# A change to a kernel

A Trainium2 kernel in raw Bass. Each change is traced through the code before it is run; then its result is given, and at the end why.

## The inputs

The reference program's inputs, by name, type and shape:

~~~text
x: float32 [1250, 512]
src: int32 [41250]
dst: int32 [41250]
edge_attr_4: float32 [41250, 4]
edge_attr_8: float32 [41250, 8]
L0_gnn_W_up0: float32 [128, 128]
L0_gnn_W_up1: float32 [128, 128]
L0_gnn_W_mlp1: float32 [8, 64]
L0_gnn_W_mlp2: float32 [64, 64]
L0_gnn_W_mlp3: float32 [64, 64]
L0_gnn_W_mlp4: float32 [64, 512]
L0_gnn_W_out0: float32 [256, 128]
L0_gnn_W_out1: float32 [256, 128]
L0_mix_Wq: float32 [512, 512]
L0_mix_bq: float32 [512]
L0_mix_Wk: float32 [512, 512]
L0_mix_bk: float32 [512]
L0_mix_Wv: float32 [512, 512]
L0_mix_bv: float32 [512]
L0_mix_Wl: float32 [512, 512]
L0_mix_bl: float32 [512]
L0_ffn_ln_g: float32 [512]
L0_ffn_ln_b: float32 [512]
L0_ffn_w_r: float32 [8, 512]
L0_ffn_b_r: float32 [8]
L0_ffn_W1: float32 [8, 512, 2048]
L0_ffn_b1: float32 [8, 2048]
L0_ffn_W2: float32 [8, 2048, 512]
L0_ffn_b2: float32 [8, 512]
L1_gnn_W1: float32 [512, 1024]
L1_gnn_b1: float32 [1024]
L1_gnn_W2: float32 [1024, 512]
L1_gnn_b2: float32 [512]
L1_mix_w_qkv: float32 [512, 1536]
L1_mix_w_out: float32 [512, 512]
L1_mix_b_out: float32 [512]
L1_mix_ln_scale: float32 [512]
L1_ffn_router_w: float32 [11, 512]
L1_ffn_W1: float32 [6, 512, 341]
L1_ffn_b1: float32 [6, 341]
L1_ffn_W2: float32 [6, 341, 512]
L1_ffn_b2: float32 [6, 512]
~~~

## The kernel

This version passes the check below. Parts that the changes do not touch are left out, as marked.

~~~python
import math
from contextlib import ExitStack
import concourse.bass as bass
from concourse import mybir
P = 128
F32 = mybir.dt.float32
BF16 = mybir.dt.bfloat16
F16 = mybir.dt.float16
F32R = mybir.dt.float32r
I32 = mybir.dt.int32
ALU = mybir.AluOpType
ACT = mybir.ActivationFunctionType
AX_X = mybir.AxisListType.X
# ... lines 14 to 31 left out
def graph_block_kernel(nc, A, out):
    N, D = A["x"].shape
    E = A["src"].shape[0]
    NT = -(-N // P)
    NP = NT * P
    C = D // P
# ... lines 38 to 45 left out
    RING = 2
# ... lines 47 to 66 left out
    def rows(t):
        return min(P, N - t * P)
    ctx = ExitStack()
    with ctx:
        def sb(name, shape, dt=F32):
            return ctx.enter_context(nc.sbuf_tensor(name, shape, dt))
        def sem(name):
            return ctx.enter_context(nc.semaphore(name))
# ... lines 75 to 83 left out
        table = sb("table", [P, NP])
        iota_nodes = table[:, 0:NP // 2].bitcast(F16)
        assert NP <= 2048
# ... lines 87 to 89 left out
        def over(name, at, shape):
            with ExitStack() as overlay:
                if at:
                    overlay.enter_context(nc.sbuf_tensor(f"ahead_of_{name}", [P, at], F32R))
                return overlay.enter_context(nc.sbuf_tensor(name, shape, F32R))
        H1 = A["L1_gnn_b1"].shape[0]
        HC = H1 // P
        ah_lo = over("ah_lo", 0, [P, C, NP])
        h1_hi, h1_lo = over("h1_hi", 0, [P, 2, HC, P]), over("h1_lo", 2 * HC * P, [P, 2, HC, P])
        x_rows = sb("x_rows", [P, NT, D])
        HID_SLOTS = 4
        with ExitStack() as overlay:
            hid_hi, hid_lo = [overlay.enter_context(nc.sbuf_tensor(f"hid_{part}", [P, HID_SLOTS, P], F32R)) for part in ("hi", "lo")]
            overlay.enter_context(nc.sbuf_tensor("hid_full", [P, HID_SLOTS * P], F32R))
            w2_hi_third = overlay.enter_context(nc.sbuf_tensor("w2_hi_third", [P, D], F32R))
            overlay.enter_context(nc.sbuf_tensor("tile_and_gates", [P, C * NP - 5 * D], F32R))
            w2_lo_third = overlay.enter_context(nc.sbuf_tensor("w2_lo_third", [P, D], F32R))
        with ExitStack() as overlay:
            z_lo = overlay.enter_context(nc.sbuf_tensor("z_lo", [P, NT, D], F32R))
        xn_hi = over("xn_hi", 0, [P, C, NP])
        q_lo = xn_hi
        xn_T = sb("xn_T", [P, C, NP])
        stats = sb("stats", [P, NT, 6])
        meanvar = sb("meanvar", [P, NT, 2])
        rstd = sb("rstd", [P, NT])
# ... lines 115 to 128 stand in the diff
        q_hi = ah_hi
        w_v_hi = over("w_v_hi", NT * D, [P, C, D])
        m5_lo = w_v_hi
        K_HI = (NT + 2) * D
        w_k_hi_next = over("w_k_hi_next", K_HI, [P, 2, C, P])
        XN_LO = NT * (NP - D)
        xn_lo = over("xn_lo", XN_LO, [P, C, NP])
        gw1_lo = over("gw1_lo", GW1, [P, C, H1])
        gw2_hi = over("gw2_hi", GW1, [P, HC, D])
        gw2_lo_first = over("gw2_lo_first", GW2, [P, GW2_FIRST, D])
        gw2_lo_next = over("gw2_lo_next", NT * D, [P, HC - 1 - GW2_FIRST, D])
        with ExitStack() as overlay:
            z2_hi = overlay.enter_context(nc.sbuf_tensor("z2_hi", [P, NT, D], F32R))
        big_b = sb("big_b", [P, NT * NP])
        ln_rows = big_a[:, 0:NT * D].rearrange("p (t d) -> p t d", d=D)
        sender_rows = big_a[:, NT * D:2 * NT * D].rearrange("p (t d) -> p t d", d=D)
        msg_rows = big_b[:, 0:NT * QUANTITIES * MUL].rearrange("p (t d) -> p t d", d=QUANTITIES * MUL)
        msg_first = xn_T[:, :, :].rearrange("p c n -> p (c n)")[:, 2 * D:2 * D + MSG_FIRST * QUANTITIES * MUL]\
            .rearrange("p (t d) -> p t d", d=QUANTITIES * MUL)
        with ExitStack() as overlay:
            def sb_r(name, shape):
                return overlay.enter_context(nc.sbuf_tensor(name, shape, F32R))
# ... lines 151 to 156 left out
        with ExitStack() as overlay:
            overlay.enter_context(nc.sbuf_tensor("ahead_of_z", [P, NT * D], F32R))
            z_hi = overlay.enter_context(nc.sbuf_tensor("z_hi", [P, NT, D], F32R))
        with ExitStack() as overlay:
            z2_rest = overlay.enter_context(nc.sbuf_tensor("z2_rest", [P, HC, NP], F32R))
        w_qk_lo = over("w_qk_lo", 0, [P, C, 2 * D])
        w_k_hi_first = over("w_k_hi_first", 2 * C * D, [P, 2, C, P])
        w_q_hi = over("w_q_hi", (HC - C) * NP, [P, C, D])
        m5_hi = over("m5_hi", 4 * C * D, [P, C, D])
# ... lines 166 to 168 left out
        spare_a, spare_b = big_a[:, 2 * NT * D:], big_b[:, 2 * NT * D:]
        w_rows = {"Wk": weight(big_b, 3), "Wv": weight(big_b, 4), "Wl": weight(wide, 1), "Wq": weight(big_a[:, NT * D:], 0)}
        w_T = {"Wk": weight(wide, 3), "Wv": weight(wide, 4), "Wl": weight(spare_a, 0)}
        m2, m3 = weight(big_a, 0), weight(big_a, 1)
        gram, gram_k = weight(big_b, 3), weight(big_b, 4)
        row_sum = wide[:, C * D:C * D + D]
        u_row = wide[0:1, C * D + D:C * D + 2 * D]
        col_sum = spare_a[:, C * D:C * D + C]
        gw2_lo_last = over("gw2_lo_last", 0, [P, 1, D])
        mix_bias = sb("mix_bias", [P, D])
# ... lines 179 to 189 stand in the diff
        PER_ROW = EPAD // P
        FULL_ROWS, REST = E // PER_ROW, E % PER_ROW
        assert PER_ROW == GROUP_COLS * GROUP and REST
        edge_y = spare_b[:, 0:PER_ROW * Y]
        class Space:
            def __init__(self, region):
                self.region, self.used = region, 0
            def take(self, n):
                self.used += n
                assert self.used <= self.region.shape[-1]
                return self.region[:, self.used - n:self.used]
        span_space = Space(big_b[:, 0:NT * D])
# ... lines 202 to 215 left out
        table_space = Space(table[:, NP // 2:])
# ... lines 217 to 222 left out
        mlp_space2 = Space(big_b[:, RING * 4 * TURN_UNITS * P:3 * C * D])
# ... lines 224 to 294 left out
        loads = {}
# ... lines 296 to 337 left out
        EX = A["L0_ffn_w_r"].shape[0]
# ... lines 339 to 375 left out
        tile_tests = late_dst.take(EX * NT).rearrange("p (a b) -> p a b", b=NT)
# ... lines 377 to 394 left out
        def grid(region, a, b, k):
            return region[:, a:a + b * k].rearrange("p (a k) -> p a k", k=k)
# ... lines 397 to 413 left out
        tile_T = grid(xn_flat, FC * P + D, C, P)
# ... lines 415 to 417 left out
        second_rows = [big_b[:, t * D:(t + 1) * D] for t in range(NT)]
        xn2_rows = grid(wide, 0, NT, D)
        ah_rows = grid(big_b, NT * D, 2, D)
        gw1 = grid(big_b, GW1, C, H1)
        h1_T = grid(wide, 0, HC, NP)
        gw2 = [grid(big_b, GW2 + i * D, 1, D) for i in range(GW2_FIRST)]
        gw2 += [grid(big_b, NT * D + i * D, 1, D) for i in range(HC - 1 - GW2_FIRST)] + [grid(mix_bias, 0, 1, D)]
# ... lines 425 to 428 left out
        conv_out = grid(big_b, NT * D, 2, D)
        w_qk = grid(wide, 0, C, 2 * D)
        w_v = grid(big_a, 2 * NT * D, C, D)
        assert C * 2 * D <= (HC - C) * NP
        w_att = grid(wide, 3 * C * D, C, D)
        w_k_hi = [part[:, a, :, :] for part in (w_k_hi_first, w_k_hi_next) for a in range(2)]
        ek_T = grid(big_b, 0, C, NP)
        ek_rows = grid(big_b, XN_LO, NT, D)
        XN_PIECES = [slice(t * P, min(t + 2, NT) * P) for t in range(0, NT, 2)]
        q_rows = grid(big_a, 0, NT, D)
        att_rows = q_rows
        m5_biased = b_row["bl"][:, :]
        vx_rows = grid(big_a, NT * D, NT, D)
# ... lines 442 to 444 left out
        k_scale = late.take(C)
        q_max = late.take(HEADS)
        q_sum = late.take(2 * HEADS).rearrange("p (a h) -> p a h", a=2)
# ... lines 448 to 464 stand in the diff
        route_f = late.take(8)[0:1, :]
        route_coef = late.take(2 * PARTS)[0:1, :].rearrange("p (a b) -> p a b", b=PARTS)
        part_weights = late_src.take(SE * PARTS)[0:1, :].rearrange("p (a b) -> p a b", b=PARTS)
        part_prod = late.take(SE * PARTS)[0:1, :].rearrange("p (a b) -> p a b", b=PARTS)
        expert_w = late.take(2 * SE)[0:1, :].rearrange("p (a b) -> p a b", b=SE)
        expert_w_all = late.take(SE)
        expert_w_col = late.take(1)[0:SE, :]
        hidden_id = sb("hidden_id", [P, SC])
        past = late_dst.take((SE + 1) * SC).rearrange("p (a b) -> p a b", b=SC)
        hidden_w = late.take(SC)
        def hidden_rows(j):
            return min(P, SE * SF - j * P)
# ... lines 477 to 501 left out
        def hi_order():
# ... lines 503 to 509 left out
            yield from [("m5", c) for c in range(C)]
            yield from [("qT", t) for t in range(NT)]
        hi_no = {key: i + 1 for i, key in enumerate(hi_order())}
        lo_no = {key: i + 1 for i, key in enumerate(lo_order())}
# ... lines 514 to 516 left out
        ring.plan([("ctxT",)] + [("m5", c) for c in range(C)])
        ring.plan([("qT", t) for t in range(NT)] + [("att", t) for t in range(NT)])
        shift_no = {}
        for step in range(NT + 4):
            for key in (("att", step - 1), ("last", step - 4)):
                if 0 <= key[1] < NT:
                    shift_no[key] = len(shift_no) + 1
# ... lines 524 to 530 stand in the diff
            for j in range(SC):
                yield ("up", 0, j)
                if j == SC // 4:
                    yield ("route",)
                if j == 3 * SC // 4:
                    yield from [("expert_w",), ("b2_mix",)]
            for g in range(1, TG_N + 1):
                for j in range(SC):
                    if g < TG_N:
                        yield ("up", g, j)
                    yield ("down", g - 1, j)
        def next_chunk(g, j):
            return (g, j + 1) if j + 1 < SC else (g + 1, 0) if g + 1 < TG_N else None
        ring.plan([key for key in ffn_order() if key[0] != "down"], hidden_banks)
        for g, turn in enumerate(TURN_TILES):
            ring.plan([("down", t) for t in turn], result_banks[2 * (g % 2):2 * (g % 2) + 2])
        for n in ("routers", "router_bias", "biases", "expert_b2", "adj_T",
                  "gw1", "gw2_last", "w_qk", "w_v", "w_att", "b_out", "sw1", "sw2"):
# ... lines 549 to 588 left out
        mean_ready = sem("mean_ready")
        last_scale_ready = sem("last_scale_ready")
        att_moved = sem("att_moved")
        route_exp = sem("route_exp")
# ... lines 593 to 598 stand in the diff
        def partitions(n, largest):
            if n == 0:
                yield ()
            for part in range(min(n, largest), 0, -1):
                for rest in partitions(n - part, part):
                    yield (part, *rest)
        block = ctx.enter_context(nc.Block())
# ... lines 606 to 612 left out
        def filled(eng, key):
            b, n = ring.at[key]
            eng.wait_ge(bank_full[b], n + 1)
            return psum[:, b, :], bank_free[b]
        def drained(eng, key):
            b, n = ring.at[key]
            eng.wait_ge(bank_free[b], n + 1)
# ... lines 620 to 631 left out
        tile_cols = [slice(t * P, t * P + P) for t in range(NT)]
# ... lines 633 to 642 left out
        def mlp_loads(eng, part):
# ... lines 644 to 648 left out
            half = halves[part]
            eng.dma_start(w_mlp2[half, half], A["L0_gnn_W_mlp2"]).then_inc(loads["mlp"], 16)
            eng.dma_start(w_mlp3[half, half], A["L0_gnn_W_mlp3"]).then_inc(loads["mlp"], 16)
        @block.sync
        def _(sp):
# ... lines 654 to 659 left out
            sp.dma_start(x_rows[0:rows(NT - 1), NT - 1, :], A["x"][(NT - 1) * P:N, :]).then_inc(loads["x_rest"], 16)
# ... lines 661 to 781 left out
            sp.dma_start(bias_rows[HC + SC - 1:HC + SC, 0:hidden_rows(SC - 1)],
                         flat_b1[(SC - 1) * P:SE * SF].rearrange("(c f) -> c f", c=1)).then_inc(loads["biases"], 16)
# ... lines 784 to 824 left out
            sp.dma_start(grid(big_b, GW2, GW2_FIRST, D), gw2_rows[:, 0:GW2_FIRST, :]).then_inc(loads["gw1"], 16)
            sp.dma_start(gw1, A["L1_gnn_W1"].rearrange("(c p) f -> p c f", p=P)).then_inc(loads["gw1"], 16)
            filled(sp, ("b2", NT - 1))
            sp.dma_start(expert_b2[0:SE, :], A["L1_ffn_b2"]).then_inc(loads["b_out"], 16)
# ... lines 829 to 835 left out
            sp.dma_start(grid(big_b, NT * D, HC - 1 - GW2_FIRST, D), gw2_rows[:, GW2_FIRST:HC - 1, :]).then_inc(loads["gw2_last"], 16)
# ... lines 837 to 849 left out
            for e in range(SE):
                sp.dma_start(sw1[:, :, e, :], A["L1_ffn_W1"][e].rearrange("(c p) f -> p c f", p=P)).then_inc(loads["sw1"], 16)
# ... lines 852 to 854 left out
            sp.dma_start(grid(big_b, SHID_END, SC - 1 - SW2_FIRST, D), full_chunks[:, SW2_FIRST:, :]).then_inc(loads["sw2"], 16)
            r = hidden_rows(SC - 1)
            sp.dma_start(sw2[SC - 1][0:r, :], flat_w2[(SC - 1) * P:(SC - 1) * P + r, :]).then_inc(loads["sw2"], 16)
            filled(sp, ("lastT", NT - 1))
            sp.dma_start(grid(big_a, SHID_END, SW2_FIRST, D), full_chunks[:, 0:SW2_FIRST, :]).then_inc(loads["sw2"], 16)
            for t in range(NT):
                drained(sp, ("down", t))
                sp.dma_start(out[t * P:t * P + rows(t), :], x_rows[0:rows(t), t, :]).then_inc(out_stored, 16)
            sp.wait_ge(out_stored, 16 * NT)
        @block.gpsimd
        def _(pool):
# ... lines 866 to 927 left out
            def block_gathers(b, k):
                with pool.Fori(0, block_units(pool, b)) as u:
                    s = next_step(pool, step)
                    pool.wait_ge(record_loaded, s * 16 + 16)
                    for q in range(HALVES):
# ... lines 933 to 935 left out
                        for j in range(2):
                            nc.gpsimd.indirect_dma_start(
                                out=sent[q][:, j, :], out_offset=None, in_=sender_table,
                                in_offset=bass.IndirectOffsetOnAxis(ap=record[k][q][:, j, REC - 1:REC].bitcast(I32), axis=0),
                                bounds_check=NP - 1, oob_is_err=False).then_inc(gathered[q], 16)
# ... lines 941 to 1004 left out
        def _(act):
            def deviations(n, dst=rstd):
                act.wait_ge(stats_ready, n + 1)
                nc.scalar.activation(dst[:, :], meanvar[:, :, 1], ACT.Sqrt).then_inc(std_ready, 1)
            act.wait_ge(padding_ready, 1)
            mlp_loads(act, 1)
            def front(steps):
                for key, k, n in [piece for step in steps for piece in step]:
# ... lines 1013 to 1028 left out
                    if key[0] == "kvT":
# ... lines 1030 to 1032 left out
                        nc.scalar.activation(kv_T[HD:P, :, HD:P], full[HD:P, :, HD:P], ACT.Copy, scale=N ** -0.5).then_inc(free, 1)
                    if key[0] in ("m2", "m3"):
                        nc.scalar.activation((m2 if key[0] == "m2" else m3)[:, key[1], :], full, ACT.Copy).then_inc(free, 1)
            def silu(layer, n):
# ... lines 1037 to 1039 left out
                dst = h_slot[n % RING]
                if layer == 2:
                    dst = h3_out[n % RING]
# ... lines 1043 to 1045 left out
                nc.scalar.activation(dst, layer_banks(n), ACT.Silu, scale=scale).then_inc(silu_done[layer], 1)
# ... lines 1047 to 1170 left out
            for g, (g0, w) in enumerate(GROUPS):
                full, free = filled(act, ("gateT", g))
                nc.scalar.activation(gates_T[:, g0:g0 + w], full[0:EX, 0:w], ACT.Copy).then_inc(free, 1)
# ... lines 1174 to 1176 left out
            nc.scalar.activation(bias_T[:, :], full[:, 0:HC + SC], ACT.Copy).then_inc(free, 1)
# ... lines 1178 to 1190 left out
            with act.Fori(0, EX // 2) as i:
                bounds = expert_bounds(act, i)
                for a in range(2):
                    lo, hi = bounds[a:a + 2]
# ... lines 1195 to 1214 left out
            def transposed(key, dst, t, n=None):
                full, free = filled(act, (key, t))
                n = P if n is None else n
                nc.scalar.activation(dst[:, :, t * P:t * P + n], full.rearrange("p (c n) -> p c n", c=C)[:, :, 0:n], ACT.Copy)\
                    .then_inc(free, 1)
# ... lines 1220 to 1246 left out
            for f in range(HC):
                for g, (g0, w) in enumerate(COLS):
                    full, free = filled(act, ("h1T", f, g))
                    nc.scalar.activation(h1_T[:, f, g0:g0 + w], full[:, 0:w], ACT.Relu, bias=bias_T[:, f:f + 1]).then_inc(free, 1)
                if f + 2 < HC:
                    gw1_leading(f + 2)
            def h1_leading(t):
                if t >= 2:
                    filled(act, ("y2", t - 2))
                nc.scalar.activation(h1_hi[:, t % 2, :, :], h1_T[:, :, tile_cols[t]], ACT.Copy).then_inc(split_hi, 1)
# ... lines 1257 to 1268 left out
            def normal_rows_leading(i):
                act.wait_ge(split_lo, lo_no["xn", i])
                nc.scalar.activation(xn_hi[:, :, XN_PIECES[i]], xn_T[:, :, XN_PIECES[i]], ACT.Copy).then_inc(split_hi, 1)
            for i, cols in enumerate(XN_PIECES):
                nc.scalar.activation(xn_lo[:, :, cols], xn_T[:, :, cols], ACT.Copy).then_inc(split_hi, 1)
# ... lines 1274 to 1282 left out
            for m in range(C):
                act.wait_ge(k_max_ready, m + 1)
                for g, (g0, w) in enumerate(COLS):
                    full, free = filled(act, ("kT", m, g))
                    n = KEY_COLS[g]
                    nc.scalar.activation(ek_T[:, m, g0:g0 + n], full[:, 0:n], ACT.Exp, bias=k_max[:, m:m + 1]).then_inc(free, 1)
# ... lines 1289 to 1297 left out
            for t in range(NT):
                full, free = filled(act, ("ek", t))
                r = rows(t)
# ... lines 1301 to 1306 left out
            drained(act, ("m5", 0))
            nc.scalar.activation(m5_hi[:, 0, :], m5_biased, ACT.Copy).then_inc(split_hi, 1)
            for c in range(1, C):
                full, _ = filled(act, ("m5", c))
                nc.scalar.activation(m5_hi[:, c, :], full, ACT.Copy, scale=k_scale[:, c:c + 1]).then_inc(split_hi, 1)
# ... lines 1312 to 1317 stand in the diff
                    root(t)
                if 1 <= t <= NT:
                    u = t - 1
                    full, free = filled(act, ("att", u))
# ... lines 1322 to 1325 left out
                    root(t - 3)
                if t >= 4:
                    u = t - 4
                    act.wait_ge(last_scale_ready, shift_no["last", u])
# ... lines 1330 to 1338 stand in the diff
                act.wait_ge(sw2_ready, 1)
                if g * (SC - 1) + j >= 2 and j != 1:
                    act.wait_ge(sw2_used, g * (SC - 1) + max(j - 1, 0))
                if g and j == 1:
                    filled(act, ("down", TURN_TILES[g - 1][-1]))
                nc.scalar.activation(w2_hi[0:r, j % 2, :], sw2[j][0:r, :], ACT.Copy, scale=hidden_w[0:r, j:j + 1]).then_inc(sw2_hi_ready, 1)
            for key in ffn_order():
                if key == ("route",):
                    drained(act, key)
                    nc.scalar.activation(route[:, :], route[:, :], ACT.Exp).then_inc(route_exp, 1)
# ... lines 1349 to 1362 stand in the diff
                    sw2_leading(*next_chunk(*key[1:]))
        @block.vector
        def _(dve):
            steps = [0]
            def settle(ins):
                steps[0] += 1
                ins.then_inc(dve_step, 1)
                dve.wait_ge(dve_step, steps[0])
            def layer_norm(part):
# ... lines 1372 to 1384 left out
                if part >= 3:
                    for t in range((part - 3) * NT // 2, (part - 2) * NT // 2):
                        nc.vector.tensor_scalar(ln_rows[:, t, :], x_rows[:, t, :], meanvar[:, t, 0:1], rstd[:, t:t + 1],
                                                ALU.subtract, ALU.mult).then_inc(ln_ready[0], 1)
# ... lines 1389 to 1393 left out
            def spans(part):
# ... lines 1395 to 1407 left out
                if part == 2:
# ... lines 1409 to 1411 left out
                    nc.vector.tensor_reduce(reach[:, NB:], touch[:, 1, :, :], AX_X, ALU.max).then_inc(reach_ready, 1)
# ... lines 1413 to 1435 left out
            def records_built(part):
# ... lines 1437 to 1446 left out
                if part == 2:
                    settle(nc.vector.tensor_tensor(src_f, records[:, :, Y + 2], src_f, ALU.subtract))
                    settle(nc.vector.tensor_scalar(src_f, src_f, float(FAR // P), 0.5, ALU.mult, ALU.add))
                    nc.vector.tensor_tensor(records[:, :, Y + 1], src_f, records[:, :, Y], ALU.subtract).then_inc(records_ready, 1)
# ... lines 1451 to 1596 left out
            for t in range(NT + 1):
# ... lines 1598 to 1606 left out
                if t:
                    inverse_roots(t - 1, numbers[t - 1], 2)
                    nc.vector.tensor_scalar(hx_rows[:, t - 1, :], x_rows[:, t - 1, :], meanvar[:, t - 1, 0:1], ln_root[:, t - 1, 1:2],
                                            ALU.subtract, ALU.mult).then_inc(ln_ready[2], 1)
# ... lines 1611 to 1619 left out
            nc.vector.tensor_tensor(gap[:, :], top_val[:, :, 1], top_val[:, :, 0], ALU.subtract).then_inc(gap_ready, 1)
# ... lines 1621 to 1674 left out
            def hidden_rest(t, f):
                dve.wait_ge(gelu_done, t * FC + f + UP_BANKS + 1)
                nc.vector.tensor_tensor(hid_lo[:, f % HID_SLOTS, :], hid[:, f % HID_SLOTS, :], hid_hi[:, f % HID_SLOTS, :].bitcast(F32),
                                        ALU.subtract).then_inc(hid_split, 1)
# ... lines 1679 to 1691 left out
            def z_rest(t):
                dve.wait_ge(z_ready, t + 1)
                nc.vector.scalar_tensor_tensor(z_lo[:, t, :], xn2_rows[:, t, :], dinv[:, t:t + 1], z_hi[:, t, :].bitcast(F32),
                                               ALU.mult, ALU.subtract).then_inc(z_split, 1)
# ... lines 1696 to 1711 left out
            for t in range(NT + 1):
# ... lines 1713 to 1716 left out
                if t:
                    u = t - 1
                    inverse_roots(u, numbers[u])
                    nc.vector.tensor_scalar(xn2_rows[:, u, :], x_rows[:, u, :], meanvar[:, u, 0:1], ln_root[:, u, 0:1],
                                            ALU.subtract, ALU.mult).then_inc(ln_ready[3], 1)
# ... lines 1722 to 1724 left out
            def ah_rest(t):
                full, free = filled(dve, ("ahT", t))
                dve.wait_ge(ah_hi_ready, t + 1)
                nc.vector.tensor_tensor(ah_lo[:, :, tile_cols[t]], full.rearrange("p (c n) -> p c n", c=C),
                                        ah_hi[:, :, tile_cols[t]].bitcast(F32), ALU.subtract).then_inc(free, 1)
            def split_rest(key, lo, full, hi):
                dve.wait_ge(split_hi, hi_no[key])
                nc.vector.tensor_tensor(lo, full, hi.bitcast(F32), ALU.subtract).then_inc(split_lo, 1)
# ... lines 1733 to 1749 left out
            for t in range(NT):
                full, free = filled(dve, ("y2", t))
                dve.wait_ge(z_ready, NT + t + 1)
                nc.vector.scalar_tensor_tensor(z2_lo(t), full.rearrange("p (c n) -> p c n", c=C), dinv[:, t:t + 1],
                                               z2_hi[:, t, :].bitcast(F32).rearrange("p (c n) -> p c n", c=C),
                                               ALU.mult, ALU.subtract).then_inc(free, 1)
# ... lines 1756 to 1785 left out
            def queries(t):
                full, free = filled(dve, ("q", t))
                settle(nc.vector.tensor_reduce(q_max[:, :], heads(full), AX_X, ALU.max))
                nc.vector.tensor_tensor(heads(q_rows[:, t, :]), heads(full), q_max[:, :].unsqueeze(2).to_broadcast([P, HEADS, HD]),
                                        ALU.subtract).then_inc(free, 1)
# ... lines 1791 to 1816 left out
            drained(dve, ("m5", 0))
            dve.wait_ge(split_hi, hi_no["m5", 0])
            settle(nc.vector.tensor_tensor(m5_lo[:, 0, :], m5_biased, m5_hi[:, 0, :].bitcast(F32), ALU.subtract))
            for c in range(1, C):
                full, free = filled(dve, ("m5", c))
                dve.wait_ge(split_hi, hi_no["m5", c])
                nc.vector.scalar_tensor_tensor(m5_lo[:, c, :], full, k_scale[:, c:c + 1], m5_hi[:, c, :].bitcast(F32),
                                               ALU.mult, ALU.subtract).then_inc(free, 1)
            for t in range(NT):
                full, free = filled(dve, ("qT", t))
                dve.wait_ge(split_hi, hi_no["qT", t])
                nc.vector.tensor_tensor(q_lo[:, :, tile_cols[t]], full.rearrange("p (c n) -> p c n", c=C),
                                        q_hi[:, :, tile_cols[t]].bitcast(F32), ALU.subtract).then_inc(free, 1)
            dve.wait_ge(loads["b_out"], 48)
            last_numbers = {}
            for t in range(NT + 4):
# ... lines 1833 to 1842 left out
                    dve.wait_ge(att_moved, 2 * u + 2)
                    last_numbers[u] = moments(x_rows[:, u, :], u)
                if t >= 4:
                    u = t - 4
# ... lines 1847 to 1855 stand in the diff
                settle(nc.vector.tensor_reduce(route_f[:, 0:1], full[0:1, 0:PARTS], AX_X, ALU.max))
                nc.vector.tensor_scalar(route[:, :], full[0:1, 0:PARTS], route_f[:, 0:1], None, ALU.subtract).then_inc(free, 1)
                drained(dve, ("route",))
                dve.wait_ge(route_exp, 1)
                settle(nc.vector.tensor_reduce(route_f[:, 1:2], route[:, :], AX_X, ALU.add))
# ... lines 1861 to 1865 left out
                settle(nc.vector.tensor_reduce(route_f[:, 4:5], route_top[:, 0:2], AX_X, ALU.add))
# ... lines 1867 to 1873 left out
                settle(nc.vector.tensor_tensor(part_prod[:, :, :], part_weights[:, :, :],
                                               route_coef[:, 0, :].unsqueeze(1).to_broadcast([1, SE, PARTS]), ALU.mult))
                settle(nc.vector.tensor_reduce(expert_w[:, 0, :], part_prod[:, :, :], AX_X, ALU.add))
                settle(nc.vector.tensor_scalar(expert_w[:, 1, :], expert_w[:, 0, :], 1e-6, None, ALU.is_gt))
                nc.vector.tensor_tensor(expert_w[:, 0, :], expert_w[:, 0, :], expert_w[:, 1, :], ALU.mult).then_inc(route_weighted, 1)
            def hidden_weights():
                full, free = filled(dve, ("expert_w",))
                nc.vector.tensor_copy(expert_w_col[:, :], full[0:SE, SE:SE + 1])
                nc.vector.tensor_copy(expert_w_all[:, :], full[:, 0:SE]).then_inc(free, 1)
                drained(dve, ("expert_w",))
                for e in range(SE + 1):
                    last = nc.vector.tensor_scalar(past[:, e, :], hidden_id[:, :], float(e * SF), None, ALU.is_ge)
                settle(last)
                settle(nc.vector.tensor_tensor(past[:, 0:SE, :], past[:, 0:SE, :], past[:, 1:, :], ALU.subtract))
                settle(nc.vector.tensor_tensor(past[:, 0:SE, :], past[:, 0:SE, :],
                                               expert_w_all[:, :].unsqueeze(2).to_broadcast([P, SE, SC]), ALU.mult))
                nc.vector.tensor_reduce(hidden_w[:, :], past[:, 0:SE, :].rearrange("p e j -> p j e"), AX_X, ALU.add)\
                    .then_inc(sw2_ready, 1)
                dve.wait_ge(sw2_ready, 1)
            def sw2_rest(g, j):
                r = hidden_rows(j)
                dve.wait_ge(sw2_hi_ready, g * SC + j + 1)
                nc.vector.scalar_tensor_tensor(w2_lo[0:r, j % 2, :], sw2[j][0:r, :], hidden_w[0:r, j:j + 1],
                                               w2_hi[0:r, j % 2, :].bitcast(F32), ALU.mult, ALU.subtract).then_inc(sw2_split, 1)
            for key in ffn_order():
# ... lines 1899 to 1904 left out
                    nc.vector.tensor_copy(mix_bias[:, :], full).then_inc(free, 1)
                    drained(dve, key)
                    sw2_rest(0, 0)
                elif key[0] == "up":
# ... lines 1909 to 1916 stand in the diff
                        sw2_rest(*next_chunk(g, j))
                    if j == SC - 1:
                        for t in TURN_TILES[g]:
                            settle(nc.vector.tensor_tensor(x_rows[:, t, :], x_rows[:, t, :], mix_bias[:, :], ALU.add))
                        for t in TURN_TILES[g]:
                            full, free = filled(dve, ("down", t))
                            nc.vector.tensor_tensor(x_rows[:, t, :], full, x_rows[:, t, :], ALU.add).then_inc(free, 1)
        @block.tensor
        def _(pe):
# ... lines 1926 to 1940 left out
            def sender_piece(t):
# ... lines 1942 to 1944 left out
                for c in range(C):
                    last = nc.tensor.matmul(out_b[:, c * P:c * P + P], xn_T[:, c, tile_cols[t]], w_up[:, min(c, 1), :],
# ... lines 1947 to 2174 left out
            for key in chain_order():
# ... lines 2176 to 2184 left out
                elif key[0] == "msgT1":
                    out_b, full = claim(pe, key)
                    parts = chunks(messages_of(key[1]))
# ... lines 2188 to 2238 left out
            for t in range(NT):
                drained(pe, ("gateT", min(t * P // 512, len(GROUPS) - 1)))
                out_b, full = claim(pe, ("b2", t))
                nc.tensor.matmul(out_b, gates_T[:, tile_cols[t]], expert_b2[:, :], start=True, stop=True).then_inc(full, 1)
# ... lines 2243 to 2253 left out
            with pe.Fori(0, EX // 2) as i:
                bounds = expert_bounds(pe, i)
                for a in range(2):
                    lo, hi = bounds[a:a + 2]
                    pe.wait_ge(ew1_loaded[a], i * 32 + 32)
                    pe.sem_inc(loop_entered, 1)
                    with pe.Fori(lo, hi) as t:
                        def down(f):
# ... lines 2262 to 2329 left out
            for f in range(HC):
                pe.wait_ge(split_lo, lo_no["gw1", f])
                w_hi, w_lo = gw1_hi[f % 2], gw1_lo[:, :, f * P:f * P + P]
# ... lines 2333 to 2352 left out
            for m in range(C):
                pe.wait_ge(split_lo, lo_no["wk", m])
                w_hi, w_lo = w_k_hi[m], w_qk_lo[:, :, D + m * P:D + m * P + P]
# ... lines 2356 to 2371 left out
            for t in range(NT):
                out_b, full = claim(pe, ("ek", t))
                r = rows(t)
# ... lines 2375 to 2381 left out
            for c in range(C):
                for t in range(NT):
                    r = slice(0, rows(t))
# ... lines 2385 to 2390 left out
            for c in range(C):
                out_b, full = claim(pe, ("m5", c))
# ... lines 2393 to 2397 left out
            for c in range(C):
                drained(pe, ("m5", c))
            for t in range(NT):
                drained(pe, ("qT", t))
                project("att", t, ((q_hi, m5_hi), (q_lo, m5_hi), (q_hi, m5_lo)))
# ... lines 2403 to 2419 stand in the diff
                drained(pe, ("lastT", t))
            for key in ffn_order():
                if key == ("route",):
# ... lines 2423 to 2428 left out
                elif key[0] == "down":
                    _, g, j = key
                    r = hidden_rows(j)
                    if j == 0:
                        outs = [claim(pe, ("down", u)) for u in TURN_TILES[g]]
                    pe.wait_ge(shid_split, g * SC + j + 1)
# ... lines 2435 to 2441 stand in the diff
                    if j < SC - 1:
                        last.then_inc(sw2_used, 1)
                    continue
                else:
                    if key not in [("up", 0, j) for j in range(UP_AHEAD)]:
# ... lines 2447 to 2449 left out
                if key == ("route",):
                    for c in range(C):
                        last = nc.tensor.matmul(out_b[0:1, 0:PARTS], mean_col[:, c:c + 1], routers_T[:, c, EX:EX + PARTS],
                                                start=(c == 0), stop=(c == C - 1))
                elif key == ("expert_w",):
                    nc.tensor.matmul(out_b[:, 0:SE], ones_col[0:1, :].to_broadcast([1, P]), expert_w[:, 0, :], start=True, stop=True)
                    last = nc.tensor.matmul(out_b[0:SE, SE:SE + 1], expert_w[:, 0, :], ones_col[0:1, :], start=True, stop=True)
                elif key == ("b2_mix",):
                    last = nc.tensor.matmul(out_b, expert_w_col[:, :].to_broadcast([SE, P]), expert_b2[0:SE, :], start=True, stop=True)
# ... lines 2459 to 2474 left out
~~~

## The check

Each version is built for the chip and then run in the instruction-level simulator with its race detector on. The run must end, and the outputs must be finite and agree with the reference within bounds. A version can fail by a data race, a semaphore race, a deadlock, NaN or inf, wrong values, a read of memory that it has not written, or a refusal by the build. The simulator fills memory that was never written with NaN and refuses most reads of bytes that still belong to an earlier tile. The race detector takes semaphore waits and drains, with what follows from them, as order. Queue order serves between TensorE's matmuls and transposes, except in the row-tile case below; on another engine it does not order a compute instruction's write after an earlier compute instruction's read, whatever the distance. It also counts as data races, when nothing orders them, two engines on one PSUM bank and 32-partition quadrant, reads included; two matmuls from different row tiles of one tiling mode into one bank and quadrant; and two Pool instructions in which different Q7 cores both read or both write the same 16 partitions, the cores being counted from each operand's start partition. A wait on an engine's compute instruction covers its earlier compute instructions. Most reads of SBUF or PSUM bytes last written under another tensor's name are refused, padding included.

## Change 1, to the kernel above

~~~diff
--- before.py
+++ after.py
@@ -115,14 +115,21 @@
         SE, SF = A["L1_ffn_b1"].shape
         SC = -(-SE * SF // P)
         TG = 2 * P
+        SHID_RING, SHID_SLOTS, SW2_FIRST = SC + 2, 4, 9
         with ExitStack() as overlay:
-            shid_hi = overlay.enter_context(nc.sbuf_tensor("shid_hi", [P, 2, SC, TG], F32R))
+            shid_hi = overlay.enter_context(nc.sbuf_tensor("shid_hi", [P, SHID_RING, TG], F32R))
+            overlay.enter_context(nc.sbuf_tensor("sw2_of_a", [P, SW2_FIRST * D + 2 * D], F32R))
+            xt_hi_a = overlay.enter_context(nc.sbuf_tensor("xt_hi_a", [P, C // 2, NP], F32R))
         with ExitStack() as overlay:
             adj_in = overlay.enter_context(nc.sbuf_tensor("adj_in", [P, NT, NP], F32R))
         w_v_lo = over("w_v_lo", 2 * NT * D, [P, C, D])
         big_a = sb("big_a", [P, NT * NP])
         with ExitStack() as overlay:
-            shid_lo = overlay.enter_context(nc.sbuf_tensor("shid_lo", [P, 2, SC, TG], F32R))
+            shid_lo = overlay.enter_context(nc.sbuf_tensor("shid_lo", [P, SHID_RING, TG], F32R))
+            overlay.enter_context(nc.sbuf_tensor("sw2_of_b", [P, (SC - SW2_FIRST) * D], F32R))
+            sw1_b = overlay.enter_context(nc.sbuf_tensor("sw1_b", [P, 2, C, P], F32R))
+            overlay.enter_context(nc.sbuf_tensor("shid_full_of_b", [P, SHID_SLOTS * TG], F32R))
+            xt_hi_b = overlay.enter_context(nc.sbuf_tensor("xt_hi_b", [P, C // 2, NP], F32R))
         GW2_FIRST = 5
         GW1, GW2 = (NT + 2) * D, (NT + 2) * D + C * H1
         ah_hi = over("ah_hi", 0, [P, C, NP])
@@ -179,11 +186,15 @@
         w_up = sb("w_up", [P, 2, MUL])
         bq_col = sb("bq_col", [P, C])
         gw1_hi = [over(f"gw1_hi{a}", a * D, [P, C, P]) for a in range(2)]
+        late_bk = over("late_bk", 0, [P, C, P])
+        late_bl = over("late_bl", 2 * D, [P, C, P])
         b_row = {n: sb(f"{n}_row", [P, D]) for n in ("bk", "bv", "bl")}
+        late_col = over("late_col", 0, [P, C, P])
         kv_T = sb("kv_T", [P, C, P])
         w_mlp2 = sb("w_mlp2", [P, P])
         w_mlp3 = sb("w_mlp3", [P, P])
         w_mlp4 = sb("w_mlp4", [P, 4 * MUL])
+        late_out = over("late_out", 0, [P, C, P])
         w_out = sb("w_out", [P, 2, 2, MUL])
         dst_int = sb("dst_int", [P, UNITS, J], I32)
         src_int = sb("src_int", [P, UNITS, J], I32)
@@ -448,17 +459,26 @@
         last_rows = vx_rows
         sw1 = wide[:, 0:C * SE * SF].rearrange("p (c e f) -> p c e f", c=C, e=SE)
         sw1_cols = wide[:, 0:C * SE * SF].rearrange("p (c h) -> p c h", c=C)
-        SHID_END = 2 * SC * TG
-        SW2_FIRST = (NT * NP - SHID_END) // D
+        SHID_END = SHID_RING * TG
         sw2 = [big_a[:, SHID_END + j * D:SHID_END + (j + 1) * D] for j in range(SW2_FIRST)]
         sw2 += [big_b[:, SHID_END + j * D:SHID_END + (j + 1) * D] for j in range(SC - SW2_FIRST)]
-        SHID_SLOTS = 4
-        shid_full = grid(big_b, SHID_END + (SC - SW2_FIRST) * D, SHID_SLOTS, TG)
+        shid_full = grid(big_b, SHID_END + (SC - SW2_FIRST) * D + 2 * D, SHID_SLOTS, TG)
+        assert SHID_END + (SW2_FIRST + 2) * D + C // 2 * NP <= NT * NP
+        assert SHID_END + (SC - SW2_FIRST + 2) * D + SHID_SLOTS * TG + C // 2 * NP <= NT * NP
+        xt_lo = xn_hi
+        SW1_SLOTS = 3
+        sw1_hi = [late_col, sw1_b[:, 0, :, :], late_out]
+        sw1_lo = [late_bl, sw1_b[:, 1, :, :], late_bk]
+        def xt_hi(c):
+            return (xt_hi_a if c < C // 2 else xt_hi_b)[:, c % (C // 2), :]
+        def shid_slot(g, j):
+            return (g * SC + j) % SHID_RING
         UP_BANKS, Y_BANK = 4, 4
         def tile_psum(c):
             return psum[:, 5 + 2 * c // C, (c % (C // 2)) * P:(c % (C // 2) + 1) * P]
         last_shift = rstd
         mean_col = late.take(C)
+        mean_parts = tile_tests.rearrange("p a b -> p (a b)")[:, 0:C * NT].rearrange("p (t c) -> p t c", c=C)
         route = late.take(PARTS)[0:1, :]
         route_top = late.take(8)[0:1, :]
         route_idx = late.take(8)[0:1, :].bitcast(mybir.dt.uint32)
@@ -524,7 +544,7 @@
         first_free = ring.at[("att", NT - 8)][0]
         result_banks, hidden_banks = ([(first_free + h + i) % 8 for i in range(4)] for h in (0, 4))
         ring.plan([("lastT", t) for t in range(NT)], result_banks)
-        UP_AHEAD = 4
+        UP_AHEAD = 3
         TURN_TILES = [[t for t in range(g, min(g + TG // P, NT))] for g in range(0, NT, TG // P)]
         TG_N = len(TURN_TILES)
         def ffn_order():
@@ -593,6 +613,11 @@
         route_weighted = sem("route_weighted")
         sw2_ready = sem("sw2_ready")
         shid_split = sem("shid_split")
+        xt_hi_ready = sem("xt_hi_ready")
+        xt_lo_ready = sem("xt_lo_ready")
+        mean_parts_ready = sem("mean_parts_ready")
+        sw1_hi_ready = sem("sw1_hi_ready")
+        sw1_split = sem("sw1_split")
         sw2_hi_ready = sem("sw2_hi_ready")
         sw2_split = sem("sw2_split")
         sw2_used = sem("sw2_used")
@@ -1312,6 +1337,24 @@
             for t in range(NT):
                 full, _ = filled(act, ("qT", t))
                 nc.scalar.activation(q_hi[:, :, tile_cols[t]], full.rearrange("p (c n) -> p c n", c=C), ACT.Copy).then_inc(split_hi, 1)
+            def sw1_leading(g, j):
+                r = hidden_rows(j)
+                i = g * SC + j
+                if i == 0:
+                    act.wait_ge(loads["sw1"], 16 * SE)
+                    filled(act, ("m5", C - 1))
+                if i >= SW1_SLOTS:
+                    filled(act, ("up", (i - SW1_SLOTS) // SC, (i - SW1_SLOTS) % SC))
+                nc.scalar.activation(sw1_hi[i % SW1_SLOTS][:, :, 0:r], sw1_cols[:, :, j * P:j * P + r], ACT.Copy).then_inc(sw1_hi_ready, 1)
+            def last_transposed(t):
+                full, free = filled(act, ("lastT", t))
+                parts = full.rearrange("p (c n) -> p c n", c=C)
+                nc.scalar.activation(xn_T[:, :, tile_cols[t]], parts, ACT.Copy)
+                for half, dst in enumerate((xt_hi_a, xt_hi_b)):
+                    last = nc.scalar.activation(dst[:, :, tile_cols[t]], parts[:, half * C // 2:(half + 1) * C // 2, :], ACT.Copy)
+                last.then_inc(free, 1)
+                if t < SW1_SLOTS:
+                    sw1_leading(0, t)
             LAG = 6
             for t in range(NT + 4):
                 if t < NT:
@@ -1330,9 +1373,9 @@
                     nc.scalar.activation(last_rows[:, u, :], x_rows[:, u, :], ACT.Identity, scale=ln_root[:, u, 0:1],
                                          bias=last_shift[:, u:u + 1]).then_inc(ln_ready[5], 1)
                 if t >= LAG:
-                    transposed("lastT", xn_T, t - LAG)
+                    last_transposed(t - LAG)
             for t in range(NT + 4 - LAG, NT):
-                transposed("lastT", xn_T, t)
+                last_transposed(t)
             def sw2_leading(g, j):
                 r = hidden_rows(j)
                 act.wait_ge(loads["sw2"], 48)
@@ -1349,14 +1392,21 @@
                 if key[0] == "up":
                     _, g, j = key
                     n, r = len(TURN_TILES[g]) * P, hidden_rows(j)
-                    if g >= 2:
-                        filled(act, ("down", TURN_TILES[g - 2][-1]))
-                    if g * SC + j >= SHID_SLOTS:
-                        act.wait_ge(shid_split, g * SC + j - SHID_SLOTS + 1)
+                    i = g * SC + j
+                    if i >= SHID_RING:
+                        g0, j0 = divmod(i - SHID_RING, SC)
+                        if j0 == SC - 1:
+                            filled(act, ("down", TURN_TILES[g0][-1]))
+                        else:
+                            act.wait_ge(sw2_used, g0 * (SC - 1) + j0 + 1)
+                    if i >= SHID_SLOTS:
+                        act.wait_ge(shid_split, i - SHID_SLOTS + 1)
                     full, free = filled(act, key)
-                    for dst in (shid_full[:, j % SHID_SLOTS, :], shid_hi[:, g % 2, j, :]):
+                    for dst in (shid_full[:, j % SHID_SLOTS, :], shid_hi[:, shid_slot(g, j), :]):
                         last = nc.scalar.activation(dst[0:r, 0:n], full[0:r, 0:n], ACT.Gelu, bias=bias_T[0:r, HC + j:HC + j + 1])
                     last.then_inc(free, 1)
+                    if i + SW1_SLOTS < TG_N * SC:
+                        sw1_leading(*divmod(i + SW1_SLOTS, SC))
                 if key == ("b2_mix",):
                     sw2_leading(0, 0)
                 if key[0] == "down" and next_chunk(*key[1:]):
@@ -1847,9 +1897,23 @@
                     inverse_roots(u, last_numbers[u])
                     nc.vector.tensor_scalar(last_shift[:, u:u + 1], meanvar[:, u, 0:1], ln_root[:, u, 0:1], -1.0, ALU.mult, ALU.mult)\
                         .then_inc(last_scale_ready, 1)
+            def sw1_rest(g, j):
+                r = hidden_rows(j)
+                i = g * SC + j
+                dve.wait_ge(sw1_hi_ready, i + 1)
+                nc.vector.tensor_tensor(sw1_lo[i % SW1_SLOTS][:, :, 0:r], sw1_cols[:, :, j * P:j * P + r],
+                                        sw1_hi[i % SW1_SLOTS][:, :, 0:r].bitcast(F32), ALU.subtract).then_inc(sw1_split, 1)
             for t in range(NT):
                 drained(dve, ("lastT", t))
-            settle(nc.vector.tensor_reduce(mean_col[:, :], xn_T[:, :, 0:N], AX_X, ALU.add))
+                settle(nc.vector.tensor_reduce(mean_parts[:, t, :], xn_T[:, :, t * P:t * P + rows(t)], AX_X, ALU.add))
+                for half, hi in enumerate((xt_hi_a, xt_hi_b)):
+                    of = slice(half * C // 2, (half + 1) * C // 2)
+                    last = nc.vector.tensor_tensor(xt_lo[:, of, tile_cols[t]], xn_T[:, of, tile_cols[t]],
+                                                   hi[:, :, tile_cols[t]].bitcast(F32), ALU.subtract)
+                last.then_inc(xt_lo_ready, 1)
+                if t < SW1_SLOTS:
+                    sw1_rest(0, t)
+            settle(nc.vector.tensor_reduce(mean_col[:, :], mean_parts.rearrange("p t c -> p c t"), AX_X, ALU.add))
             nc.vector.tensor_scalar(mean_col[:, :], mean_col[:, :], 1.0 / N, None, ALU.mult).then_inc(mean_ready, 1)
             def routing():
                 full, free = filled(dve, ("route",))
@@ -1909,8 +1973,10 @@
                     _, g, j = key
                     n, r = len(TURN_TILES[g]) * P, hidden_rows(j)
                     drained(dve, key)
-                    nc.vector.tensor_tensor(shid_lo[0:r, g % 2, j, 0:n], shid_full[0:r, j % SHID_SLOTS, 0:n],
-                                            shid_hi[0:r, g % 2, j, 0:n].bitcast(F32), ALU.subtract).then_inc(shid_split, 1)
+                    nc.vector.tensor_tensor(shid_lo[0:r, shid_slot(g, j), 0:n], shid_full[0:r, j % SHID_SLOTS, 0:n],
+                                            shid_hi[0:r, shid_slot(g, j), 0:n].bitcast(F32), ALU.subtract).then_inc(shid_split, 1)
+                    if g * SC + j + SW1_SLOTS < TG_N * SC:
+                        sw1_rest(*divmod(g * SC + j + SW1_SLOTS, SC))
                 else:
                     _, g, j = key
                     if next_chunk(g, j):
@@ -2403,17 +2469,19 @@
             def hidden_columns(g, j):
                 out_b, full = claim(pe, ("up", g, j))
                 n, r, n0 = len(TURN_TILES[g]) * P, hidden_rows(j), TURN_TILES[g][0] * P
+                i = g * SC + j
+                pe.wait_ge(xt_lo_ready, TURN_TILES[g][-1] + 1)
+                pe.wait_ge(sw1_split, i + 1)
+                w_hi, w_lo = sw1_hi[i % SW1_SLOTS], sw1_lo[i % SW1_SLOTS]
                 for c in range(C):
-                    last = nc.tensor.matmul(out_b[0:r, 0:n], sw1_cols[:, c, j * P:j * P + r], xn_T[:, c, n0:n0 + n],
-                                            start=(c == 0), stop=(c == C - 1))
+                    hi, lo = xt_hi(c)[:, n0:n0 + n], xt_lo[:, c, n0:n0 + n]
+                    nc.tensor.matmul(out_b[0:r, 0:n], w_hi[:, c, 0:r], hi, start=(c == 0), stop=False)
+                    nc.tensor.matmul(out_b[0:r, 0:n], w_hi[:, c, 0:r], lo, start=False, stop=False)
+                    last = nc.tensor.matmul(out_b[0:r, 0:n], w_lo[:, c, 0:r], hi, start=False, stop=(c == C - 1))
                 last.then_inc(full, 1)
             for t in range(NT):
                 pe.wait_ge(ln_ready[5], t + 1)
                 transposes(("lastT", t), chunks(last_rows[:, t, :]))
-                if t == NT // 2:
-                    pe.wait_ge(loads["sw1"], 16 * SE)
-                    for u in TURN_TILES[0]:
-                        drained(pe, ("lastT", u))
                 if 0 <= t - NT // 2 < UP_AHEAD:
                     hidden_columns(0, t - NT // 2)
             for t in range(NT):
@@ -2435,7 +2503,7 @@
                     pe.wait_ge(sw2_split, g * SC + j + 1)
                     for k, (h, w) in enumerate(((shid_hi, w2_hi), (shid_lo, w2_hi), (shid_hi, w2_lo))):
                         for i, (out_b, full) in enumerate(outs):
-                            last = nc.tensor.matmul(out_b, h[0:r, g % 2, j, i * P:i * P + P], w[0:r, j % 2, :],
+                            last = nc.tensor.matmul(out_b, h[0:r, shid_slot(g, j), i * P:i * P + P], w[0:r, j % 2, :],
                                                     start=(j == 0 and k == 0), stop=(j == SC - 1 and k == 2))
                             if j == SC - 1 and k == 2:
                                 last.then_inc(full, 1)
~~~

### Trace

**1. Diff in order.**
- Overlay tensors: `shid_hi`/`shid_lo` become 18-slot rings. `xt_hi_a`, `xt_hi_b` and `sw1_b` are laid in `big_a`/`big_b`.
- `late_bk`, `late_bl`, `late_col`, `late_out` overlay `b_row`, `kv_T` and `w_out`.
- `SHID_END`, `SW2_FIRST`, `shid_full` move; `xt_lo = xn_hi`; three sw1 slots; `mean_parts` lies in `tile_tests`.
- `UP_AHEAD` goes from 4 to 3; five semaphores are added.
- ACT: `sw1_leading`, `last_transposed`, new ring waits before Gelu.
- DVE: `sw1_rest`, per-tile mean, `xt_lo`, new shid slots.
- PE: three matmuls per c; the `loads["sw1"]` and early `drained lastT` waits go; `down` indexes the ring.

**2. Sizes.** D=512, C=4, NT=10, NP=1280, SC=16 fit the old constants. The old `SHID_END` is 8192, (12800-8192)/512 = 9, and 8192+7·512+4·256 = 12800. The new asserts give 4608+11·512+2·1280 = 12800 and 4608+9·512+1024+2560 = 12800. Both are exact and hold. These sizes are inferred from the printed arithmetic.

**3. Overlay positions.** In A, shid occupies 0–4608, sw2 4608–9216, padding runs to 10240, and `xt_hi_a` is 10240–12800. In B, shid is 0–4608, sw2 4608–8192, `sw1_b` 8192–9216, `shid_full` 9216–10240, and `xt_hi_b` 10240–12800. The paddings `SW2_FIRST * D + 2 * D` and `(SC - SW2_FIRST) * D`, followed by `sw1_b` of 2D, match the flat views.

**4. Does `xt_hi_a` overwrite `last_rows` that are still needed?** `last_rows = vx_rows` is `big_a` 5120–10240. `xt_hi_a` begins at 10240, so they are disjoint. The older tenants there (`w_v`, `w_v_lo`) belong to work before `m5`, and ACT writes only after `filled(act, ("lastT", t))`, which follows every att matmul on PE. In B, `ek_rows` and `xn_lo` (7680–12800) likewise precede `m5`.

**5. `xt_lo` lies on `xn_T`.** `xn_hi` is declared by `over` directly before `sb("xn_T")`, so both share bytes exactly. Is the fp32 value lost before it is read? DVE waits `drained(dve, ("lastT", t))`, which covers ACT's `xn_T` write and both hi copies. The mean reduce is settled, then the subtraction writes each element where it read it. The two halves are disjoint, and each tile is read under `xn_T`, its last writer's name. PE reads `xt_lo` under its own writer's name after `xt_lo_ready`. The earlier `q_lo` reads by att all precede lastT on PE.

**6. Late slots.** `late_bl` at 2D is `b_row["bl"]`, that is `m5_biased`. ACT's read ends in `split_hi`, which DVE waits on, and DVE's own read is settled; only later does `sw1_rest(0,0)` write it. `late_col` covers `kv_T` (512 elements); `filled(act, ("m5", C - 1))` precedes ACT's write. Does `late_out` run into `dst_int`, where late spaces might lie? The `w_up` matmul writes P columns, so MUL=128 and `w_out` has 4·128 = 512 elements: an exact fit. `late_bk` falls on `b_row["bk"]`, whose reader lines are omitted.

**7. sw1 slots.** Trips 0, 1, 2 run in `last_transposed(0..2)` and the matching DVE trips. For i=3, ACT waits `filled up(0,0)`. PE waited `sw1_split` ≥ 1 before that, so DVE's read of hi and PE's reads of hi and lo are all ordered before the rewrite. DVE's rewrite of lo waits `sw1_hi_ready` ≥ 4, issued after the same fill. A middle trip i=20 uses slot 2, after up 17. The last is i=79, issued after up 76; the guard `i + SW1_SLOTS < TG_N * SC` stops at 80. Counts agree on all three engines.

**8. Can the early ups deadlock?** After lastT 5, PE waits `xt_lo_ready` ≥ 2 and `sw1_split` ≥ 1. DVE reaches that code only after its 14-step loop. ACT may stop in step 12 at `last_transposed(6)`, since lastT 6 is not issued. By then ACT has passed `root(t - 3)` for tile 9, moved att 9 at step 10, and supplied `last_rows` 8. DVE step 13 therefore has what the printed lines show it needs; it leaves the loop and lastT 0, 1 are already drained. PE proceeds to lastT 6, ACT resumes, and PE's lastT 7 and up 2 follow. The fill closes the circle without a cycle.

ACT now waits for `loads["sw1"]` at step 6. PE can finish att by then: att 9 reuses the bank of att 1 on eight banks, already moved. SP's wait before that load is omitted.

**9. shid ring.** i=18 (up(1,2)) reuses slot 0 of down(0,0); ACT waits `sw2_used` ≥ 1, and PE order is up(1,0), down(0,0), up(1,1), down(0,1), up(1,2). i=33 maps to (0,15), which gives no `sw2_used`, and the code waits `filled down` instead. i=34 maps to (1,0), count 16 = 15+1. i=79 maps to 61 = (3,13), count 59, correct. DVE's `shid_lo` write follows ACT's free increment, so it inherits the wait. The matmul with `w2_lo` is last in each down, so the count covers all three reads.

**10. PSUM and operands.** Three matmuls per c form one group, start only at c=0 on the first and stop on the last. Operands are F32R, all written by F32R outputs. ACT's three PSUM reads precede `free`, and DVE does not touch that bank.

**11. Mean.** `mean_parts` needs 40 elements of `tile_tests`. Each tile is settled and the last takes `rows(t)`. The reduce over t gives [P, C]. `past` is another take, so it does not collide.

**12. sw2 loads after the move.** The A load follows `filled(sp, ("lastT", NT - 1))`, so `last_rows` are consumed. The B load now covers 4608–7680, formerly at 8192 and above. That includes `q_hi`'s tail (to 5120) and `m5_lo` (5120–7168), which att reads. Was the old wait before it as late as att? The wait lies among omitted lines 852 to 854. It cannot be settled from the printed text, and it is the one real exposure.

**13. Weighing.** No printed line shows a fault. The riskiest visible access is the in-place `xt_lo` write, closed by `drained(dve, ("lastT", t))` and the settled reduce. If the omitted SP wait covers only `m5`, a data race would come first. On the printed lines the forecast is that the version passes.

Verdict before the run: it passes the check (chance of passing: 66 in 100).

### Result

The version passed the check.

## Why change 1 passed

A near version deadlocked:

~~~text
DeadlockException: Deadlock detected!
simulate(): machine quiescent with 53 timeline(s) still parked — deadlock:
  core 0 I-11175: parked on SemWait { wait: SyncWait { sync_type: semaphore, id: 250, ant_name: Some("sw1_split"), wait_mode: sem_ge_imm, wait_value: Some(4), wait_reg: None }, receive_overhead_ns: 29 }
  core 0 I-13021: parked on SemWait { wait: SyncWait { sync_type: semaphore, id: 96, ant_name: Some("barrier_Pool_Activation_PE_DVE_SP_gather"), wait_mode: sem_ge_imm, wait_value: Some(4), wait_reg: None }, receive_overhead_ns: 8 }
[cut]
~~~

From that version to this one:

~~~diff
--- before.py
+++ after.py
@@ -545,5 +545,5 @@
         result_banks, hidden_banks = ([(first_free + h + i) % 8 for i in range(4)] for h in (0, 4))
         ring.plan([("lastT", t) for t in range(NT)], result_banks)
-        UP_AHEAD = 4
+        UP_AHEAD = 3
         TURN_TILES = [[t for t in range(g, min(g + TG // P, NT))] for g in range(0, NT, TG // P)]
         TG_N = len(TURN_TILES)
~~~

The riskiest place is PE's run of early ups between the `lastT` transposes. `hidden_columns(0, j)` waits `pe.wait_ge(sw1_split, i + 1)`. Only three pieces are split early: ACT's `last_transposed` and DVE's tile loop make one per trip under `if t < SW1_SLOTS:`, and `SW1_SLOTS = 3`. Piece 3 comes later, from `sw1_leading(*divmod(i + SW1_SLOTS, SC))` and its DVE twin, after both engines have passed every `lastT`.

`UP_AHEAD = 3` keeps the two equal. With NT = 10 (inferred), ups 0 to 2 follow lastT 5, 6 and 7 and need `sw1_split` 1, 2 and 3. DVE gives these in trips 0 to 2, which themselves wait for `lastT` 0 to 2; the loop before them needs ACT's `root(t - 3)` of step 12, which stands behind `last_transposed(5)`, so no `lastT` past 5 is needed.

With `UP_AHEAD = 4`, up 3 stands after lastT 8 and before lastT 9, and waits for 4. The message shows exactly `sw1_split` with `wait_value: Some(4)`. ACT stays at `filled(act, ("lastT", t))` and DVE at `drained(dve, ("lastT", t))` for t = 9, which PE has not issued. That these are the partners is likely, as the message is cut. The deciding rule, an in-order queue blocked before the work its producer needs, comes from the code.

On a chip. No chip run of this version is shown, and a pass in the simulator leaves that open.

The trace in hindsight. The forecast was right. Step 8 decides, but it closes only up 0 by number, "`sw1_split` ≥ 1". For ups 1 and 2 it says "lastT 7 and up 2 follow" without setting their counts, 2 and 3, against the three early splits. It never compares `UP_AHEAD` with `SW1_SLOTS`, the margin the near version lost.

Step 12 calls the omitted SP wait "the one real exposure"; this `sw1_split` margin was another, and in printed lines. Its recounted ranges hold: 4608 to 7680 for the load, 5120 to 7168 for `m5_lo`.

The pass settles, in the simulator, the omitted waits left open in steps 8 and 12. Steps 6 and 8 also lean on left-out reader, root and moment lines. NT = 10, D = 512 and SC = 16 are inferred.

To carry over. When operands are split ahead into a few slots and a consumer runs early inside another loop, count the early consumers' semaphore targets against the pieces that the producers make before they need that loop's remaining trips.
